# A change to a kernel

A Trainium2 kernel in raw Bass. Each change is traced through the code before it is run; then its result is given, and at the end why.

## The inputs

The reference program's inputs, by name, type and shape:

~~~text
x: float32 [8, 128, 256]
ctx_1024: float32 [8, 128, 128]
g_xattn: float32 [1]
g_ffn: float32 [1]
L0_xattn_Wq: float32 [256, 256]
L0_xattn_bq: float32 [256]
L0_xattn_Wk: float32 [128, 256]
L0_xattn_bk: float32 [256]
L0_xattn_Wv: float32 [128, 256]
L0_xattn_bv: float32 [256]
L0_xattn_Wkv_dca: float32 [128, 512]
L0_xattn_bkv_dca: float32 [512]
L0_xattn_qn_w: float32 [16]
L0_xattn_qn_b: float32 [16]
L0_xattn_kn_w: float32 [16]
L0_xattn_kn_b: float32 [16]
L0_xattn_kn_dca_w: float32 [16]
L0_xattn_kn_dca_b: float32 [16]
L0_xattn_Wo: float32 [256, 256]
L0_xattn_bo: float32 [256]
L0_ffn_W_up: float32 [1024, 256]
L0_ffn_b_up: float32 [1024]
L0_ffn_W_down: float32 [128, 1024]
L0_ffn_b_down: float32 [128]
L0_ffn_W_q: float32 [1024, 128]
L0_ffn_keys: float32 [8, 45, 2, 64]
L0_ffn_down_embed: float32 [2048, 128]
L0_ffn_up_embed: float32 [2048, 256]
~~~

## The kernel

This version passes the check below. Parts that the changes do not touch are left out, as marked.

~~~python
from contextlib import ExitStack
import concourse.bass as bass
from concourse import mybir
def gated_xattn_peer_kernel(
    nc: bass.Bass,
    x: bass.AP,
    x_t: bass.AP,
    y_t: bass.AP,
    gates: bass.AP,
    w_q: bass.AP,
    b_q: bass.AP,
    w_kv: bass.AP,
    b_kv: bass.AP,
    ln_wb: bass.AP,
    w_o: bass.AP,
    b_o: bass.AP,
    w_up_t: bass.AP,
    b_up: bass.AP,
    w_down_t: bass.AP,
    b_down: bass.AP,
    w_ret: bass.AP,
    keys_t: bass.AP,
# ... lines 23 to 26 left out
):
# ... lines 28 to 31 left out
    ALU = mybir.AluOpType
    ACT = mybir.ActivationFunctionType
    X = mybir.AxisListType.X
    P = 128
    B, S, D = x.shape
    DY, KEYS = y_t.shape[1:]
    DCA = 16
    MAIN = KEYS - DCA
    H, HD = 16, D // 16
    G = D // P
    HG = H // G
    DC = w_up_t.shape[1]
    NC = DC // P
    NK = keys_t.shape[2]
    NH, K = 8, 8
    HK = NH * K
    NE = 2048
    EC = NE // P
    PAIRS = P // 2
    QP = 16
    EPS_X, EPS_QK = 1e-5, 1e-6
    SCALE = HD ** -0.5
    ctx = ExitStack()
    with ctx:
        def sb(name, shape, dt=f32):
            return ctx.enter_context(nc.sbuf_tensor(name, shape, dt))
        def ps(name, shape, dt=f32):
            return ctx.enter_context(nc.psum_tensor(name, shape, dt))
        def sem(name):
            return ctx.enter_context(nc.semaphore(name))
# ... lines 62 to 64 left out
        side_mask = sb("side_mask", [P, 2])
# ... lines 66 to 71 left out
        bqkv = sb("bqkv", [P, 3 * D])
# ... lines 73 to 81 left out
        keys_sb = sb("keys_sb", [P, 8, NK])
        simw = sb("simw", [P, 2 * NH * NK])
        down_sb = sb("down_sb", [P, EC, P])
        up_sb = sb("up_sb", [P, EC, D])
# ... lines 86 to 90 left out
        def heads_area(i, h):
            return area[:, i * H * P:(i + 1) * H * P].rearrange("p (h c) -> p h c", h=h)
        def mask_area(i, a):
            return area[:, i * PAIRS * P // 2:(i + 1) * PAIRS * P // 2].bitcast(bf16).rearrange("p (a b) -> p a b", a=a)
# ... lines 95 to 98 left out
        SUM = HD
        o = 4 * H * P
        v_ext = area[:, o:o + B * H * 2 * (HD + 1)].rearrange("p (b h s d) -> p b h s d", b=B, h=H, s=2)
        o += B * H * 2 * (HD + 1)
        bv_side = area[:, o:o + 2 * D].rearrange("p (s n) -> p s n", s=2)
        o += 2 * D
        ctx_part = area[:, o:o + 2 * D].rearrange("p (h s d) -> p h s d", h=H, s=2)
        wq_sb = area2[:, 0:512].rearrange("p (g n) -> p g n", g=G)
# ... lines 107 to 113 left out
        wret_sb = area4[:, 0:1024].rearrange("p (c n) -> p c n", n=P)
# ... lines 115 to 177 left out
        bank = [ps(f"bank{i}", [P, 512]) for i in range(4)]
        wide = ps("wide", [P, 2048])
        bank += [wide[:, i * 512:(i + 1) * 512] for i in range(4)]
        bank = [b[:, :] for b in bank]
        made = {}
        def s(name):
            if name not in made:
                made[name] = ctx.enter_context(nc.semaphore(name))
            return made[name]
        def reuse(eng, name, count):
            if not isinstance(count, int) or count > 0:
                eng.wait_ge(s(name), count)
        def wait_apart(eng, name):
            eng.sem_inc(s(name), 1)
        class Chain:
            def __init__(self, eng, name):
                self.eng, self.sem, self.base, self.n = eng, s(name), 0, 0
            def link(self, ins, meanwhile=None):
                self.n += 1
                ins.then_inc(self.sem, 1)
                if meanwhile:
                    meanwhile()
                self.eng.wait_ge(self.sem, self.base + self.n)
        def steps(eng, body, ahead, chain=None, behind=0):
            for t in range(-ahead, 1 + behind):
                n0 = chain.n if chain else 0
                body(t)
            count = chain.n - n0 if chain else 0
            before = chain.base + chain.n if chain else 0
            with eng.Fori(1 + behind, B - ahead) as t:
                if chain:
                    chain.base, chain.n = t * count + (before - (1 + behind) * count), 0
                body(t)
                assert not chain or chain.n == count
            if chain:
                chain.base, chain.n = before + (B - ahead - 1 - behind) * count, 0
            for t in range(B - ahead, B + behind):
                body(t)
        def there(t):
            return not isinstance(t, int) or 0 <= t < B
        sides = ((0, 0, MAIN), (1, MAIN, KEYS))
        z_bank = (5, 6, 3, 4)
        pair_bank = (5, 6, 7, 5)
        block = ctx.enter_context(nc.Block())
        @block.sync
        def _(sp):
            def load_tile(t):
                reuse(sp, "v_ps", t)
                sp.dma_start(x_tile[:, :, :], x_t[bass.ds(t, 1)].rearrange("a p g n -> (a p) g n")).then_inc(s("tile_in"), 16)
                sp.dma_start(y_main[:, 0:MAIN], y_t[bass.ds(t, 1), :, 0:MAIN].rearrange("a p n -> (a p) n")).then_inc(s("tile_in"), 16)
                sp.dma_start(y_dca[:, MAIN:P], y_t[bass.ds(t, 1), :, MAIN:P].rearrange("a p n -> (a p) n")).then_inc(s("tile_in"), 16)
            sp.dma_start(wq_sb[:, :, :], w_q.rearrange("(g p) n -> p g n", p=P)).then_inc(s("wqkv_in"), 16)
            sp.dma_start(wkv_sb[:, :, :], w_kv.rearrange("a p n -> p a n")).then_inc(s("wqkv_in"), 16)
            sp.dma_start(bqkv[:, 0:D], b_q.unsqueeze(0).broadcast_to([P, D])).then_inc(s("wqkv_in"), 16)
            sp.dma_start(bqkv[0:MAIN, D:3 * D], b_kv[0:1, :].broadcast_to([MAIN, 2 * D])).then_inc(s("wqkv_in"), 16)
            sp.dma_start(bqkv[MAIN:P, D:3 * D], b_kv[1:2, :].broadcast_to([DCA, 2 * D])).then_inc(s("wqkv_in"), 16)
            sp.dma_start(x1[:, :, :], x.rearrange("b p n -> p b n")).then_inc(s("x_in"), 16)
            sp.wait_ge(s("y_zero"), 2)
            load_tile(0)
            sp.dma_start(gate_in[:, :], gates.unsqueeze(0).broadcast_to([P, 2])).then_inc(s("gate_in"), 16)
            sp.dma_start(bo_t[:, :], b_o.unsqueeze(0).broadcast_to([P, D])).then_inc(s("gate_in"), 16)
            sp.dma_start(wb[:, :], ln_wb).then_inc(s("wb_in"), 16)
            sp.dma_start(wo_sb[:, :, :], w_o.rearrange("(g p) n -> p g n", p=P)).then_inc(s("wo_in"), 16)
            sp.dma_start(wup_sb[:, :, :], w_up_t.rearrange("(g p) n -> p g n", p=P)).then_inc(s("ffn_in"), 16)
            sp.dma_start(bup_sb[:, :], b_up).then_inc(s("ffn_in"), 16)
            sp.dma_start(wdown_sb[:, :, :], w_down_t.rearrange("(c p) n -> p c n", p=P)).then_inc(s("ffn_in"), 16)
            sp.dma_start(bdown_sb[:, :], b_down).then_inc(s("ffn_in"), 16)
            sp.dma_start(wret_sb[:, :, :], w_ret.rearrange("(c p) n -> p c n", p=P)).then_inc(s("ret_in"), 16)
            sp.dma_start(keys_sb[:, :, :], keys_t).then_inc(s("ret_in"), 16)
            sp.dma_start(down_sb[:, :, :], down_t.rearrange("p (c r) -> p c r", r=P)).then_inc(s("ret_in"), 16)
            sp.dma_start(up_sb[:, :, :], up.rearrange("(c r) n -> r c n", r=P)).then_inc(s("ret_in"), 16)
            with sp.Fori(1, B) as t:
                load_tile(t)
            def spread_lo(t):
                row = lo_scratch[bass.ds(t, 1)]
                sp.wait_ge(s("lo_ready"), t + 1)
                for side in range(2):
                    sp.dma_start(row[:, :, side, :].rearrange("a j k -> (a j) k"),
                                 lo_bf[side * PAIRS:(side + 1) * PAIRS, :]).then_inc(s("lo_stored"), 16)
                sp.wait_ge(s("lo_stored"), (t + 1) * 32)
                reuse(sp, "pick_r_ready", t)
                sp.dma_start(lo_all[:, :, :].rearrange("p a b -> p (a b)"),
                             row.rearrange("a j s k -> a (j s k)").broadcast_to([P, PAIRS * P])).then_inc(s("lo_all_in"), 16)
            def store(t):
                sp.wait_ge(s("y_ready"), t + 1)
                sp.dma_start(out[bass.ds(t, 1)].rearrange("a p n -> (a p) n"), y_out[:, :]).then_inc(s("y_stored"), 16)
            def experts(t):
                if there(t + 2):
                    spread_lo(t + 2)
                if there(t):
                    store(t)
            steps(sp, experts, 2)
            sp.wait_ge(s("y_stored"), 16 * B)
# ... lines 271 to 294 left out
            pool.tensor_tensor(x1[:, :, :], x1[:, :, :], bo_t[:, :].unsqueeze(1).broadcast_to([P, B, D]), ALU.add).then_inc(s("x1_ready"), 1)
# ... lines 296 to 304 left out
            def rstd_x1(t):
                pool.wait_ge(s("var1_ready"), t + 1)
                reuse(pool, "xn1_ready", t)
                pool.tensor_tensor(rstd1[:, :], var1[:, :], minus_half[:, 0:1], ALU.pow).then_inc(s("rstd1_ready"), 1)
            def attention(t):
                if there(t - 1):
                    rstd_x1(t - 1)
                if there(t + 1):
                    diagonals(t + 1)
# ... lines 314 to 317 left out
        def _(act):
# ... lines 319 to 321 left out
            def squares(t):
                act.wait_ge(s("qk_ready"), t + 1)
                reuse(act, "qk_ss_ready", t)
                act.activation(qk_sq[:, :, :], qk[:, :, :], ACT.Square).then_inc(s("qk_sq_ready"), 1)
# ... lines 326 to 334 left out
            def exps(t):
                for g in range(G):
                    hs = slice(g * HG, (g + 1) * HG)
                    act.wait_ge(s("shifted_ready"), G * t + g + 1)
                    reuse(act, "prob_t_ps", G * t + (g + 1 - G))
                    act.activation(prob[:, hs, :], shifted[:, hs, :], ACT.Exp, scale=SCALE).then_inc(s("prob_ready"), 1)
# ... lines 341 to 347 left out
            def take_ctx(t):
                act.wait_ge(s("ctx_t_ps"), t + 1)
                reuse(act, "attn_ps", t)
                act.activation(ctx_t[:, :, :].rearrange("p g c -> p (g c)"), bank[3][:, 0:D], ACT.Copy).then_inc(s("ctx_t_ready"), 1)
            def take_xn1(t):
                act.wait_ge(s("xn1_t_ps"), t + 1)
                act.activation(xn1_t[:, :, bass.ds(t * P, P)], bank[3][:, 0:D].rearrange("p (g c) -> p g c", c=P),
                               ACT.Copy).then_inc(s("xn1_t_ready"), 1)
            def attention(t):
                if there(t):
                    exps(t)
# ... lines 359 to 362 left out
                if there(t):
                    take_prob(t)
                if there(t - 1):
                    take_xn1(t - 1)
                if there(t):
                    take_ctx(t)
            steps(act, attention, 2, behind=1)
            act.wait_ge(s("ffn_in"), 64)
            act.wait_ge(s("simw_ps"), 2)
            for side in range(2):
                for odd in range(2):
                    act.activation(simw[:, side * NH * NK:(side + 1) * NH * NK].rearrange("p (h o k) -> p h o k", o=2, k=NK)[:, :, odd, :],
                                   bank[3 + side + 2 * odd][:, 0:NH // 2 * NK].rearrange("p (h k) -> p h k", k=NK), ACT.Copy).then_inc(s("simw_ready"), 1)
            def silu_up(t, half):
                reuse(act, "down_ps", t)
                act.wait_ge(s("up_ps"), 2 * t + half + 1)
                for c in range(NC // 2):
                    i = half * NC // 2 + c
                    last = act.activation(h_t[:, i, :], bank[3 + half][:, c * P:(c + 1) * P], ACT.Silu, bias=bup_sb[:, i:i + 1])
                last.then_inc(s("h_t_ready"), 1)
            def take_hp(t):
                act.wait_ge(s("down_ps"), t + 1)
                act.activation(hp_t[:, bass.ds(t * P, P)], bank[2][:, 0:P], ACT.Identity, bias=bdown_sb[:, 0:1]).then_inc(s("hp_ready"), 1)
                reuse(act, "sim_ps", t)
                act.activation(hp[:, :], bank[2][:, 0:P], ACT.Identity, bias=bdown_sb[:, 0:1]).then_inc(s("hp_ready"), 1)
            def part_z(t, part, q):
                left = ("z_ps", "z_rest_ps", "z_low_ps")[part]
                if part == q == 0:
                    reuse(act, "z_sel_ps", 4 * t)
                act.wait_ge(s(left), 4 * t + q + 1)
                act.activation(z_part[:, part, :, 4 * q:4 * q + 4].rearrange("p t c -> p c t"),
                               bank[z_bank[q]].rearrange("p (c t) -> p c t", t=P),
                               ACT.Copy).then_inc(s(("z_top_ready", "z_mid_ready", "z_low_ready")[part]), 1)
            def exp_best(t):
                act.wait_ge(s("bshift_ready"), t + 1)
                reuse(act, "by_token_ready", t)
                act.activation(bexp[:, :, :], bshift[:, :, :], ACT.Exp).then_inc(s("bexp_ready"), 1)
# ... lines 400 to 408 left out
            def tanh_act(t):
                act.wait_ge(s("act_in_ready"), t + 1)
                reuse(act, "wt_hi_ready", t)
                act.activation(act_tanh[:, :], act_in[:, :], ACT.Tanh, scale=0.5).then_inc(s("act_tanh_ready"), 1)
# ... lines 413 to 421 left out
            def numbers(t):
                act.wait_ge(s("part_ready"), t + 1)
                reuse(act, "by_k_ps", t)
                act.activation(by_token[:, 0, :, :], part_u[:, 0:1, :].broadcast_to([P, 2, HK]), ACT.Copy)
                act.activation(by_token[:, 1, 0, :], part_u[:, 1, :], ACT.Copy)
                act.activation(by_token[:, 1, 1, :], part_u[:, 1, :], ACT.Copy, bias=float(EC)).then_inc(s("numbers_ready"), 1)
            def experts(t):
                if there(t + 2):
                    silu_up(t + 2, 0)
                if there(t):
                    tanh_act(t)
                if there(t + 2):
                    silu_up(t + 2, 1)
                if there(t + 1):
                    part_z(t + 1, 0, 0)
                    part_z(t + 1, 0, 1)
                if there(t + 2):
                    take_hp(t + 2)
                if there(t + 1):
                    for part, q in ((1, 0), (1, 1), (0, 2), (2, 0), (2, 1), (0, 3)):
                        part_z(t + 1, part, q)
                    take_by_k(t + 1)
                if there(t):
                    take_wt(t, 0)
                    take_wt(t, 1)
                if there(t + 1):
                    part_z(t + 1, 1, 2)
                    part_z(t + 1, 1, 3)
                if there(t):
                    take_wt(t, 2)
                    take_wt(t, 3)
                if there(t + 1):
                    part_z(t + 1, 2, 2)
                    part_z(t + 1, 2, 3)
                if there(t + 2):
                    exp_best(t + 2)
                    numbers(t + 2)
            steps(act, experts, 2)
        @block.vector
        def _(dve):
            chain = Chain(dve, "dve_step")
            link = chain.link
            dve.wait_ge(s("wqkv_in"), 80)
            tensors = [wq_sb[:, 0, :], wq_sb[:, 1, :], wkv_sb[:, 0, 0:D], wkv_sb[:, 1, 0:D], bqkv[:, 0:D], bqkv[:, D:2 * D]]
            tensors = [a.rearrange("p (h d) -> p h d", d=HD) for a in tensors]
            for i, a in enumerate(tensors):
                last = dve.tensor_reduce(means[:, i, :], a, X, ALU.add)
            link(last)
            link(dve.tensor_scalar(means[:, :, :], means[:, :, :], 1.0 / HD, None, ALU.mult))
            for i, a in enumerate(tensors):
                last = dve.tensor_tensor(a, a, means[:, i, :].unsqueeze(2).broadcast_to([P, H, HD]), ALU.subtract)
            last.then_inc(s("wqk_ready"), 1)
            dve.wait_ge(s("side_mask_ready"), 1)
            for side in range(2):
                dve.tensor_scalar(bv_side[:, side, :], bqkv[:, 2 * D:3 * D], side_mask[:, side:side + 1], None, ALU.mult)
            dve.tensor_copy(v_ext[:, :, :, :, SUM].rearrange("p b h s -> p (b h) s"), side_mask[:, :].unsqueeze(1).broadcast_to([P, B * H, 2]))
            dve.wait_ge(s("mean_ps"), 1)
            for g in range(G):
                last = dve.tensor_tensor(wq_sb[:, g, :], wq_sb[:, g, :], bank[0][:, 0:D], ALU.subtract)
            last.then_inc(s("wq_ready"), 1)
            dve.wait_ge(s("x_in"), 16)
            for t in range(B):
                last = dve.bn_stats(xstat[:, t, :], x1[:, t, :])
            link(last)
            for t in range(B):
                last = dve.bn_aggr(xmv[:, t, :], xstat[:, t, :])
            link(last)
            dve.tensor_scalar(xvar[:, :], xmv[:, :, 1], EPS_X, None, ALU.add).then_inc(s("xvar_ready"), 1)
            dve.wait_ge(s("gate_ready"), 1)
            dve.wait_ge(s("ident_ready"), 1)
            dve.tensor_scalar(minus_ident[:, :], ident[:, :], -1.0, None, ALU.mult).then_inc(s("minus_ident_ready"), 1)
            dve.tensor_scalar(half_gate[:, :], gate[:, 1:2], 0.5, None, ALU.mult)
            dve.tensor_scalar(bo_t[:, :], bo_t[:, :], gate[:, 0:1], None, ALU.mult).then_inc(s("bo_ready"), 1)
            def bias_qkv(t):
                dve.wait_ge(s("qk_ps"), t + 1)
# ... lines 497 to 518 left out
            def norm_qk(t):
                reuse(dve, "qk_t_ps", t)
                dve.tensor_tensor(qkn[:, :, :], qk[:, :, :], root[:, :].unsqueeze(2).broadcast_to([P, 2 * H, HD]),
                                  ALU.mult).then_inc(s("qkn_ready"), 1)
# ... lines 523 to 535 left out
            def take_context(t):
                pv = [bank[1 + g][:, 0:HG * 2 * (HD + 1)].rearrange("p (h s d) -> p h s d", h=HG, s=2) for g in range(G)]
                for g in range(G):
                    dve.wait_ge(s("pv_ps"), G * t + g + 1)
                    last = dve.reciprocal(rsum[:, g * HG:(g + 1) * HG, :], pv[g][:, :, :, SUM])
                link(last)
                for g in range(G):
                    hs = slice(g * HG, (g + 1) * HG)
                    reuse(dve, "ctx_ready", t)
                    last = dve.tensor_tensor(ctx_part[:, hs, :, :], pv[g][:, :, :, 0:HD],
                                             rsum[:, hs, :].unsqueeze(3).broadcast_to([P, HG, 2, HD]), ALU.mult)
                last.then_inc(s("pv_read"), 1)
                dve.wait_ge(s("pv_read"), t + 1)
                reuse(dve, "ctx_t_ps", t)
                dve.tensor_tensor(ctx_sb[:, :].rearrange("p (h d) -> p h d", d=HD), ctx_part[:, :, 0, :], ctx_part[:, :, 1, :],
                                  ALU.add).then_inc(s("ctx_ready"), 1)
            def residual(t):
                row = x1[:, bass.ds(t, 1), :]
                dve.wait_ge(s("attn_ps"), t + 1)
                dve.scalar_tensor_tensor(row, bank[0][:, 0:D].unsqueeze(1), gate[:, 0:1], row, ALU.mult, ALU.add).then_inc(s("x1_done"), 1)
                dve.wait_ge(s("x1_done"), t + 1)
                wait_apart(dve, "dve_passed")
                link(dve.bn_stats(stat1[:, :], row.rearrange("p a n -> p (a n)")))
                wait_apart(dve, "dve_passed")
                link(dve.bn_aggr(mv1[:, :], stat1[:, :]))
                reuse(dve, "rstd1_ready", t)
                dve.tensor_scalar(var1[:, :], mv1[:, 1:2], EPS_X, None, ALU.add).then_inc(s("var1_ready"), 1)
            def norm_x1(t):
                dve.wait_ge(s("rstd1_ready"), t + 1)
                reuse(dve, "xn1_t_ps", t)
                dve.tensor_scalar(xn1[:, :].unsqueeze(1), x1[:, bass.ds(t, 1), :], mv1[:, 0:1], rstd1[:, :], ALU.subtract, ALU.mult).then_inc(s("xn1_ready"), 1)
            def attention(t):
                if there(t):
                    softmax_shift(t)
# ... lines 570 to 575 left out
                if there(t + 2):
                    var_qk(t + 2)
                    norm_qk(t + 2)
                if there(t):
                    take_context(t)
            dve.wait_ge(s("xrstd_ready"), 1)
            dve.wait_ge(s("x1_ready"), 1)
            steps(dve, attention, 2, chain, behind=1)
            def top_keys(t):
                dve.wait_ge(s("sim_ps"), t + 1)
                wait_apart(dve, "dve_passed")
                sims = [bank[side][:, h * NK:(h + 1) * NK] for side in range(2) for h in range(NH)]
                for i, sim in enumerate(sims):
                    last = dve.max(top_v[:, i, :], sim)
                link(last)
                wait_apart(dve, "dve_passed")
                for i, sim in enumerate(sims):
                    last = dve.max_index(top_i[:, i, :], top_v[:, i, :], sim)
                last.then_inc(s("top_ready"), 1)
                dve.tensor_tensor(sums[:, :, :, :], top_v[:, 0:NH, :].unsqueeze(3).broadcast_to([P, NH, K, K]),
                                  top_v[:, NH:2 * NH, :].unsqueeze(2).broadcast_to([P, NH, K, K]), ALU.add)
                dve.wait_ge(s("top_ready"), t + 1)
                link(dve.tensor_copy(top_f[:, :, :], top_i[:, :, :].rearrange("p g a -> p a g")))
                wait_apart(dve, "dve_passed")
            def top_experts(t):
                for h in range(NH):
                    last = dve.max(best[:, h, :], sums[:, h, :, :].rearrange("p a b -> p (a b)"))
                link(last)
                dve.tensor_tensor(bshift[:, :, :], best[:, :, :], best[:, :, 0:1].broadcast_to([P, NH, K]), ALU.subtract).then_inc(s("bshift_ready"), 1)
                for h in range(NH):
                    last = dve.max_index(pick[:, h, :], best[:, h, :], sums[:, h, :, :].rearrange("p a b -> p (a b)"))
                link(last)
                flat = pick[:, :, :].rearrange("p h k -> p (h k)")
                dve.tensor_scalar(pick2[:, 0, :], flat, 3, None, ALU.logical_shift_right)
                link(dve.tensor_scalar(pick2[:, 1, :], flat, K - 1, None, ALU.bitwise_and))
                link(dve.tensor_copy(pick2f[:, :].rearrange("p (k s h) -> p k s h", s=2, h=NH), pick2[:, :, :].rearrange("p s (h k) -> p k s h", k=K)))
                link(dve.tensor_tensor(one_hot[:, :, :], iota8[:, :, :], pick2f[:, :].unsqueeze(1).broadcast_to([P, K, 2 * HK]), ALU.is_equal))
                def sum_exps():
                    dve.wait_ge(s("bexp_ready"), t + 1)
                    dve.tensor_reduce(bsum[:, :], bexp[:, :, :], X, ALU.add)
                def invert_sums():
                    dve.reciprocal(brec[:, :], bsum[:, :])
                def probabilities():
                    reuse(dve, "by_k_ps", t)
                    for side in range(2):
                        last = dve.tensor_tensor(by_token[:, 2, side, :].rearrange("p (h k) -> p h k", k=K), bexp[:, :, :],
                                                 brec[:, :].unsqueeze(2).broadcast_to([P, NH, K]), ALU.mult)
                    last.then_inc(s("by_token_ready"), 1)
                link(dve.tensor_tensor(chosen[:, :, :].rearrange("p a (k g) -> p a k g", k=K), one_hot[:, :, :].rearrange("p a (k g) -> p a k g", k=K),
                                       top_f[:, :, :].unsqueeze(2).broadcast_to([P, K, K, 2 * NH]), ALU.mult))
                sum_exps()
                link(dve.tensor_reduce(side_i[:, :, :, :].rearrange("p k s h -> p (k s h)"), chosen[:, :, :].rearrange("p a x -> p x a"), X, ALU.add))
                invert_sums()
                link(dve.scalar_tensor_tensor(expert_u[:, :].rearrange("p (h k) -> p k h", k=K), side_i[:, :, 0, :], float(NK), side_i[:, :, 1, :],
                                              ALU.mult, ALU.add))
                reuse(dve, "numbers_ready", t)
                dve.tensor_scalar(part_u[:, 0, :], expert_u[:, :], P - 1, None, ALU.bitwise_and)
                dve.tensor_scalar(part_u[:, 1, :], expert_u[:, :], 7, None, ALU.logical_shift_right).then_inc(s("part_ready"), 1)
                probabilities()
                dve.wait_ge(s("part_ready"), t + 1)
                reuse(dve, "lo_stored", 32 * t)
                dve.tensor_copy(lo_bf[:, :], part_u[:, 0, :]).then_inc(s("lo_ready"), 1)
            def mask_rows(t):
                dve.wait_ge(s("lo_all_in"), 16 * (t + 1))
                reuse(dve, "z_sel_ps", 4 * t)
                dve.tensor_scalar(pick_r[:, :, :], lo_all[:, :, :], iota_p[:, 0:1], None, ALU.is_equal).then_inc(s("pick_r_ready"), 1)
            def mask_hi(t):
                dve.wait_ge(s("by_k_ready"), 4 * (t + 1))
                reuse(dve, "wt_hi_ready", t)
                dve.tensor_tensor(pick_hi[:, :, :], lo_hi_k[:, 1:2, :].broadcast_to([P, 2 * EC, PAIRS]), iota_hi[:, :, :],
                                  ALU.is_equal).then_inc(s("pick_hi_ready"), 1)
            def mask_k(t, quarter):
                rows = slice(quarter * P // 4, (quarter + 1) * P // 4)
                reuse(dve, "wt_e_ps", 4 * t)
                last = dve.tensor_tensor(pick_k[:, rows, :], lo_hi_k[:, 0:1, :].broadcast_to([P, P // 4, PAIRS]), iota_lo[:, rows, :], ALU.is_equal)
                if quarter == 3:
                    last.then_inc(s("pick_k_ready"), 1)
            def select_z(t):
                dve.wait_ge(s("pick_hi_ready"), t + 1)
                for q in range(4):
                    dve.wait_ge(s("z_sel_ps"), 4 * t + q + 1)
                    for side in range(2):
                        rows = slice(side * PAIRS, (side + 1) * PAIRS)
                        last = dve.tensor_tensor(z_sel[rows, q * QP:(q + 1) * QP, :],
                                                 bank[pair_bank[q]].rearrange("p (j s c) -> p j s c", s=2, c=EC)[rows, :, side, :],
                                                 pick_hi[rows, side * EC:(side + 1) * EC, q * QP:(q + 1) * QP].rearrange("p c j -> p j c"), ALU.mult)
                    last.then_inc(s("z_sel_read"), 1)
                dve.wait_ge(s("z_sel_read"), 4 * (t + 1))
                link(dve.tensor_reduce(z_k[:, :], z_sel[:, :, :], X, ALU.add))
                dve.tensor_tensor(act_in[:, :], z_k[:, :], prob_k[:, :], ALU.mult).then_inc(s("act_in_ready"), 1)
            def weights(t, meanwhile):
                meanwhile(0)
                dve.wait_ge(s("act_tanh_ready"), t + 1)
                link(dve.scalar_tensor_tensor(wt[:, :], act_tanh[:, :], 1.0, act_in[:, :], ALU.add, ALU.mult), lambda: meanwhile(1))
                link(dve.tensor_copy(wt_part[:, 0, :], wt[:, :]))
                link(dve.tensor_tensor(wt_rest[:, :], wt[:, :], wt_part[:, 0, :], ALU.subtract), lambda: meanwhile(2))
                link(dve.tensor_copy(wt_part[:, 1, :], wt_rest[:, :]))
                reuse(dve, "wt_e_ps", 4 * t)
                link(dve.tensor_tensor(wt_part[:, 2, :], wt_rest[:, :], wt_part[:, 1, :], ALU.subtract), lambda: meanwhile(3))
                for part in range(3):
                    last = dve.tensor_tensor(wt_hi[:, part, :, :], pick_hi[:, :, :],
                                             wt_part[:, part:part + 1, :].broadcast_to([P, 2 * EC, PAIRS]), ALU.mult)
                last.then_inc(s("wt_hi_ready"), 1)
            def finish(t):
                dve.wait_ge(s("out_ps"), t + 1)
                reuse(dve, "y_stored", 16 * t)
                dve.scalar_tensor_tensor(y_out[:, :].unsqueeze(1), bank[2][:, 0:D].unsqueeze(1), half_gate[:, 0:1], x1[:, bass.ds(t, 1), :],
                                         ALU.mult, ALU.add).then_inc(s("y_ready"), 1)
            def experts(t):
                if there(t):
                    select_z(t)
                    weights(t, lambda i: mask_k(t, i))
                if there(t + 1):
                    mask_rows(t + 1)
                    mask_hi(t + 1)
                if there(t + 2):
                    top_keys(t + 2)
                    top_experts(t + 2)
                if there(t):
                    finish(t)
            dve.wait_ge(s("iota_ready"), 1)
            steps(dve, experts, 2, chain)
        @block.tensor
        def _(pe):
            mm = pe.matmul
            def transpose(to, what):
                return pe.transpose(to, what, ident[:, :])
            def qkv(t):
# ... lines 704 to 708 left out
                for i, (to, done) in enumerate(((bank[1][:, D:2 * D], "qk_ps"), (bank[2][:, 0:D], "v_ps"))):
                    cols = slice(i * D, (i + 1) * D)
                    mm(to, y_main[:, :], wkv_sb[:, 0, cols], start=True, stop=False)
                    mm(to, y_dca[:, :], wkv_sb[:, 1, cols], start=False, stop=True).then_inc(s(done), 1)
            def turn_qk(t):
                flat = qkn[:, :, :].rearrange("p h d -> p (h d)")
                pe.wait_ge(s("qkn_ready"), t + 1)
                reuse(pe, "ctx_t_ready", t - 1)
                reuse(pe, "k_t_ready", 2 * t)
                for i in range(2 * G):
                    last = transpose(bank[3][:, i * P:(i + 1) * P], flat[:, i * P:(i + 1) * P])
                last.then_inc(s("qk_t_ps"), 1)
            def scores(t):
                pe.wait_ge(s("q_t_ready"), t + 1)
                for g in range(G):
                    pe.wait_ge(s("k_diag_ready"), G * t + g + 1)
                    reuse(pe, "prob_t_ready", G * t + (g + 1 - G))
                    for half in range(2):
                        last = mm(bank[4 + 2 * g + half], q_t[:, g, :],
                                  k_diag[:, g, half * HG // 2:(half + 1) * HG // 2, :].rearrange("p h c -> p (h c)"), start=True, stop=True)
                    last.then_inc(s("scores_ready"), 1)
# ... lines 730 to 735 left out
            def context(t):
                pe.wait_ge(s("v_ready"), min(t + 3, B) if isinstance(t, int) else t + 3)
                for g in range(G):
                    pe.wait_ge(s("prob_t_ready"), G * t + g + 1)
# ... lines 740 to 743 left out
            def turn_ctx(t):
                pe.wait_ge(s("ctx_ready"), t + 1)
                pe.wait_ge(s("k_t_ready"), 2 * min(t + 2, B) if isinstance(t, int) else 2 * (t + 2))
                reuse(pe, "xn1_t_ready", t)
                for g in range(G):
                    last = transpose(bank[3][:, g * P:(g + 1) * P], ctx_sb[:, g * P:(g + 1) * P])
                last.then_inc(s("ctx_t_ps"), 1)
            def project(t):
                pe.wait_ge(s("ctx_t_ready"), t + 1)
                reuse(pe, "x1_done", t)
                for g in range(G):
                    last = mm(bank[0][:, 0:D], ctx_t[:, g, :], wo_sb[:, g, :], start=g == 0, stop=g == G - 1)
                last.then_inc(s("attn_ps"), 1)
            def turn_xn1(t):
                pe.wait_ge(s("xn1_ready"), t + 1)
                pe.wait_ge(s("k_t_ready"), 2 * min(t + 3, B) if isinstance(t, int) else 2 * (t + 3))
                pe.wait_ge(s("ctx_t_ready"), t + 1)
                for g in range(G):
                    last = transpose(bank[3][:, g * P:(g + 1) * P], xn1[:, g * P:(g + 1) * P])
                last.then_inc(s("xn1_t_ps"), 1)
            def attention(t):
                if there(t + 2):
                    qkv(t + 2)
# ... lines 767 to 779 left out
            pe.wait_ge(s("ident_ready"), 1)
            pe.wait_ge(s("wqk_ready"), 1)
            pe.wait_ge(s("mean_w_ready"), 1)
            for g in range(G):
                last = mm(bank[0][:, 0:D], mean_w[:, :], wq_sb[:, g, :], start=g == 0, stop=g == G - 1)
            last.then_inc(s("mean_ps"), 1)
            pe.wait_ge(s("wq_ready"), 1)
            pe.wait_ge(s("wo_in"), 16)
            steps(pe, attention, 2, behind=1)
            pe.wait_ge(s("ret_in"), 64)
            pe.wait_ge(s("xn1_t_ready"), B)
            for i in range(2 * NH):
                rows = slice(i % 2 * (P // 2), (i % 2 + 1) * (P // 2))
                h = i % NH // 2
                last = mm(bank[3 + i // NH + i % 2 * 2][:, h * NK:(h + 1) * NK], wret_sb[rows, i // 2, :], keys_sb[rows, i // 2, :], start=True, stop=True)
                if i >= 2 * NH - 2:
                    last.then_inc(s("simw_ps"), 1)
            pe.wait_ge(s("ffn_in"), 64)
            pe.wait_ge(s("simw_ready"), 4)
            pe.wait_ge(s("minus_ident_ready"), 1)
            def layer_up(t):
                reuse(pe, "z_low_ready", 4 * (t - 1))
                for half in range(2):
                    for c in range(NC // 2):
                        i = half * NC // 2 + c
                        for d in range(G):
                            last = mm(bank[3 + half][:, c * P:(c + 1) * P], wup_sb[:, d, i * P:(i + 1) * P], xn1_t[:, d, bass.ds(t * P, P)],
                                      start=d == 0, stop=d == G - 1)
                    last.then_inc(s("up_ps"), 1)
# ... lines 809 to 811 left out
                reuse(pe, "y_ready", t - 2)
                for c in range(NC):
                    last = mm(bank[2][:, 0:P], wdown_sb[:, c, :], h_t[:, c, :], start=c == 0, stop=c == NC - 1)
                last.then_inc(s("down_ps"), 1)
            def similarities(t):
                pe.wait_ge(s("hp_ready"), 2 * (t + 1))
                reuse(pe, "top_ready", t)
                for side in range(2):
                    last = mm(bank[side][:, 0:NH * NK], hp[:, :], simw[:, side * NH * NK:(side + 1) * NH * NK], start=True, stop=True)
                last.then_inc(s("sim_ps"), 1)
            def inner(t, q):
                if q == 0:
                    reuse(pe, "z_sel_read", 4 * t)
# ... lines 825 to 832 left out
            def take_off(t, part, q):
                pe.wait_ge(s(("z_top_ready", "z_mid_ready")[part]), 4 * t + q + 1)
                mm(bank[z_bank[q]].rearrange("p (c t) -> p c t", t=P), minus_ident[:, :], z_part[:, part, :, 4 * q:4 * q + 4].rearrange("p t c -> p c t"),
                   start=False, stop=True, skip_group_check=True).then_inc(s(("z_rest_ps", "z_low_ps")[part]), 1)
# ... lines 837 to 844 left out
            def gather(t):
                pe.wait_ge(s("pick_r_ready"), t + 1)
                pe.wait_ge(s("z_low_ready"), 4 * (t + 1))
                reuse(pe, "wt_e_ready", 8 * t)
                for q in range(4):
                    if q == 3:
                        pe.wait_ge(s("z_sel_read"), 4 * t + 1)
                    for j in range(QP):
                        pair = q * QP + j
                        for part in range(3):
                            last = mm(bank[pair_bank[q]][:, j * 2 * EC:(j + 1) * 2 * EC].rearrange("p (s c) -> p s c", c=EC), pick_r[:, pair, :],
                                      z_part[:, part, :, :].rearrange("p (s j) c -> p s j c", s=2)[:, :, pair, :], start=part == 0, stop=part == 2)
                    last.then_inc(s("z_sel_ps"), 1)
# ... lines 858 to 867 left out
                    for part in range(3):
                        last = mm(bank[pair_bank[q]][:, j * 2 * EC:(j + 1) * 2 * EC], pick_k[:, :, pair], wt_hi[:, part, :, pair],
                                  start=part == 0, stop=part == 2)
                last.then_inc(s("wt_e_ps"), 1)
            def combine(t):
                pe.wait_ge(s("wt_e_ready"), 8 * (t + 1))
                pe.wait_ge(s("by_k_ready"), 4 * min(t + 2, B) if isinstance(t, int) else 4 * (t + 2))
                for c in range(EC):
                    last = mm(bank[2][:, 0:D], wt_e[:, c, :], up_sb[:, c, :], start=c == 0, stop=c == EC - 1)
                last.then_inc(s("out_ps"), 1)
            def experts(t):
                if there(t + 2):
                    layer_up(t + 2)
                if there(t + 1):
                    inner(t + 1, 0)
                    inner(t + 1, 1)
                if there(t + 2):
                    layer_down(t + 2)
                if there(t + 1):
                    take_off(t + 1, 0, 0)
                    take_off(t + 1, 0, 1)
                    inner(t + 1, 2)
                if there(t + 2):
                    similarities(t + 2)
                if there(t + 1):
                    take_off(t + 1, 1, 0)
                    take_off(t + 1, 1, 1)
                    inner(t + 1, 3)
                    turn_by_token(t + 1)
                if there(t):
                    scatter(t, 0)
                    scatter(t, 1)
                if there(t + 1):
                    take_off(t + 1, 0, 2)
                    take_off(t + 1, 0, 3)
                if there(t):
                    scatter(t, 2)
                    scatter(t, 3)
                if there(t + 1):
                    take_off(t + 1, 1, 2)
                    take_off(t + 1, 1, 3)
                if there(t):
                    combine(t)
                if there(t + 1):
                    gather(t + 1)
            steps(pe, experts, 2)
def kernel(**inputs):
    import numpy as np
    import concourse.bacc as bacc
    from concourse import mybir as _mybir
    from concourse.bass_utils import run_bass_kernel_spmd
    a = {k.removeprefix("L0_"): np.asarray(v) for k, v in inputs.items()}
    D, H, HD, P, DCA = 256, 16, 16, 128, 16
    def heads_apart(w):
        return w.reshape(*w.shape[:-1], H, 2, HD).swapaxes(-3, -2).reshape(*w.shape[:-1], 2 * D)
    xn = [a["xattn_qn_w"], a["xattn_qn_b"], a["xattn_kn_w"], a["xattn_kn_b"], a["xattn_kn_dca_w"], a["xattn_kn_dca_b"]]
    keys = a["ffn_keys"].transpose(2, 0, 3, 1)
    keys = keys.reshape(8, P, keys.shape[3]).transpose(1, 0, 2)
    laid = {
        "x": a["x"],
        "x_t": a["x"].reshape(8, P, D // P, P).transpose(0, 3, 2, 1),
        "y_t": a["ctx_1024"].swapaxes(1, 2),
        "gates": np.concatenate([a["g_xattn"], a["g_ffn"]]),
        "w_q": a["xattn_Wq"],
        "b_q": a["xattn_bq"],
        "w_kv": np.stack([heads_apart(np.concatenate([a["xattn_Wk"], a["xattn_Wv"]], 1)), a["xattn_Wkv_dca"]]),
        "b_kv": np.stack([heads_apart(np.concatenate([a["xattn_bk"], a["xattn_bv"]])), a["xattn_bkv_dca"]]),
        "ln_wb": np.stack([np.tile(v, P // HD) for v in xn], 1),
        "w_o": a["xattn_Wo"],
        "b_o": a["xattn_bo"],
        "w_up_t": a["ffn_W_up"].T,
        "b_up": a["ffn_b_up"].reshape(-1, P).T,
        "w_down_t": a["ffn_W_down"].T,
        "b_down": a["ffn_b_down"].reshape(P, 1),
        "w_ret": a["ffn_W_q"],
        "keys_t": keys,
        "down_t": a["ffn_down_embed"].T,
        "up": a["ffn_up_embed"],
    }
    nc = bacc.Bacc("TRN2", target_bir_lowering=False, num_devices=1)
    arrays, args = {}, []
    for name, v in laid.items():
        v = np.ascontiguousarray(v)
        arrays[name] = v
        args.append(nc.dram_tensor(name, v.shape, _mybir.dt.from_np(v.dtype), kind="ExternalInput").ap())
    scratch = nc.dram_tensor("lo_scratch", (8, 64, 2, 64), _mybir.dt.bfloat16, kind="Internal").ap()
    out = nc.dram_tensor("out", (8, P, D), _mybir.dt.float32, kind="ExternalOutput").ap()
    gated_xattn_peer_kernel(nc, *args, scratch, out)
    r = run_bass_kernel_spmd(nc, [arrays], core_ids=[0])
    return r.results[0]["out"]
~~~

## The check

Each version is built for the chip and then run in the instruction-level simulator with its race detector on. The run must end, and the outputs must be finite and agree with the reference within bounds. A version can fail by a data race, a semaphore race, a deadlock, NaN or inf, wrong values, a read of memory that it has not written, or a refusal by the build. The simulator fills memory that was never written with NaN and refuses most reads of bytes that still belong to an earlier tile.

## Change 1, to the kernel above

~~~diff
--- before.py
+++ after.py
@@ -198,21 +198,27 @@
                 if meanwhile:
                     meanwhile()
                 self.eng.wait_ge(self.sem, self.base + self.n)
-        def steps(eng, body, ahead, chain=None, behind=0):
-            for t in range(-ahead, 1 + behind):
+        def steps(eng, body, ahead, chain=None, behind=0, first=None, before={}):
+            def step(t):
+                if t in before:
+                    before[t]()
                 n0 = chain.n if chain else 0
                 body(t)
-            count = chain.n - n0 if chain else 0
-            before = chain.base + chain.n if chain else 0
+                return chain.n - n0 if chain else 0
+            for t in range(-ahead if first is None else first, 1 + behind):
+                count = step(t)
+            done = chain.base + chain.n if chain else 0
             with eng.Fori(1 + behind, B - ahead) as t:
                 if chain:
-                    chain.base, chain.n = t * count + (before - (1 + behind) * count), 0
+                    chain.base, chain.n = t * count + (done - (1 + behind) * count), 0
                 body(t)
                 assert not chain or chain.n == count
             if chain:
-                chain.base, chain.n = before + (B - ahead - 1 - behind) * count, 0
+                chain.base, chain.n = done + (B - ahead - 1 - behind) * count, 0
             for t in range(B - ahead, B + behind):
-                body(t)
+                step(t)
+        def at(t, *which):
+            return isinstance(t, int) and t in which
         def there(t):
             return not isinstance(t, int) or 0 <= t < B
         sides = ((0, 0, MAIN), (1, MAIN, KEYS))
@@ -237,16 +243,20 @@
             sp.dma_start(gate_in[:, :], gates.unsqueeze(0).broadcast_to([P, 2])).then_inc(s("gate_in"), 16)
             sp.dma_start(bo_t[:, :], b_o.unsqueeze(0).broadcast_to([P, D])).then_inc(s("gate_in"), 16)
             sp.dma_start(wb[:, :], ln_wb).then_inc(s("wb_in"), 16)
+            sp.dma_start(wret_sb[:, :, :], w_ret.rearrange("(c p) n -> p c n", p=P)).then_inc(s("ret_in"), 16)
+            sp.dma_start(keys_sb[:, :, :], keys_t).then_inc(s("ret_in"), 16)
+            load_tile(1)
             sp.dma_start(wo_sb[:, :, :], w_o.rearrange("(g p) n -> p g n", p=P)).then_inc(s("wo_in"), 16)
+            load_tile(2)
             sp.dma_start(wup_sb[:, :, :], w_up_t.rearrange("(g p) n -> p g n", p=P)).then_inc(s("ffn_in"), 16)
             sp.dma_start(bup_sb[:, :], b_up).then_inc(s("ffn_in"), 16)
             sp.dma_start(wdown_sb[:, :, :], w_down_t.rearrange("(c p) n -> p c n", p=P)).then_inc(s("ffn_in"), 16)
             sp.dma_start(bdown_sb[:, :], b_down).then_inc(s("ffn_in"), 16)
-            sp.dma_start(wret_sb[:, :, :], w_ret.rearrange("(c p) n -> p c n", p=P)).then_inc(s("ret_in"), 16)
-            sp.dma_start(keys_sb[:, :, :], keys_t).then_inc(s("ret_in"), 16)
-            sp.dma_start(down_sb[:, :, :], down_t.rearrange("p (c r) -> p c r", r=P)).then_inc(s("ret_in"), 16)
-            sp.dma_start(up_sb[:, :, :], up.rearrange("(c r) n -> r c n", r=P)).then_inc(s("ret_in"), 16)
-            with sp.Fori(1, B) as t:
+            load_tile(3)
+            sp.dma_start(down_sb[:, :, :], down_t.rearrange("p (c r) -> p c r", r=P)).then_inc(s("experts_in"), 16)
+            load_tile(4)
+            sp.dma_start(up_sb[:, :, :], up.rearrange("(c r) n -> r c n", r=P)).then_inc(s("experts_in"), 16)
+            with sp.Fori(5, B) as t:
                 load_tile(t)
             def spread_lo(t):
                 row = lo_scratch[bass.ds(t, 1)]
@@ -366,14 +376,15 @@
                     take_xn1(t - 1)
                 if there(t):
                     take_ctx(t)
-            steps(act, attention, 2, behind=1)
-            act.wait_ge(s("ffn_in"), 64)
-            act.wait_ge(s("simw_ps"), 2)
-            for side in range(2):
-                for odd in range(2):
-                    act.activation(simw[:, side * NH * NK:(side + 1) * NH * NK].rearrange("p (h o k) -> p h o k", o=2, k=NK)[:, :, odd, :],
-                                   bank[3 + side + 2 * odd][:, 0:NH // 2 * NK].rearrange("p (h k) -> p h k", k=NK), ACT.Copy).then_inc(s("simw_ready"), 1)
+            def take_simw():
+                act.wait_ge(s("simw_ps"), 2)
+                for side in range(2):
+                    for odd in range(2):
+                        act.activation(simw[:, side * NH * NK:(side + 1) * NH * NK].rearrange("p (h o k) -> p h o k", o=2, k=NK)[:, :, odd, :],
+                                       bank[4 + side + 2 * odd][:, 0:NH // 2 * NK].rearrange("p (h k) -> p h k", k=NK), ACT.Copy).then_inc(s("simw_ready"), 1)
             def silu_up(t, half):
+                if half == 0 and at(t, 0):
+                    act.wait_ge(s("ffn_in"), 64)
                 reuse(act, "down_ps", t)
                 act.wait_ge(s("up_ps"), 2 * t + half + 1)
                 for c in range(NC // 2):
@@ -437,6 +448,9 @@
                     part_z(t + 1, 0, 1)
                 if there(t + 2):
                     take_hp(t + 2)
+                if at(t, -1):
+                    exp_best(0)
+                    numbers(0)
                 if there(t + 1):
                     for part, q in ((1, 0), (1, 1), (0, 2), (2, 0), (2, 1), (0, 3)):
                         part_z(t + 1, part, q)
@@ -453,10 +467,11 @@
                 if there(t + 1):
                     part_z(t + 1, 2, 2)
                     part_z(t + 1, 2, 3)
-                if there(t + 2):
+                if there(t + 2) and not at(t, -2):
                     exp_best(t + 2)
                     numbers(t + 2)
-            steps(act, experts, 2)
+            steps(act, attention, 2, behind=1, before={-1: take_simw, B: lambda: experts(-2)})
+            steps(act, experts, 2, first=-1)
         @block.vector
         def _(dve):
             chain = Chain(dve, "dve_step")
@@ -471,14 +486,6 @@
             for i, a in enumerate(tensors):
                 last = dve.tensor_tensor(a, a, means[:, i, :].unsqueeze(2).broadcast_to([P, H, HD]), ALU.subtract)
             last.then_inc(s("wqk_ready"), 1)
-            dve.wait_ge(s("side_mask_ready"), 1)
-            for side in range(2):
-                dve.tensor_scalar(bv_side[:, side, :], bqkv[:, 2 * D:3 * D], side_mask[:, side:side + 1], None, ALU.mult)
-            dve.tensor_copy(v_ext[:, :, :, :, SUM].rearrange("p b h s -> p (b h) s"), side_mask[:, :].unsqueeze(1).broadcast_to([P, B * H, 2]))
-            dve.wait_ge(s("mean_ps"), 1)
-            for g in range(G):
-                last = dve.tensor_tensor(wq_sb[:, g, :], wq_sb[:, g, :], bank[0][:, 0:D], ALU.subtract)
-            last.then_inc(s("wq_ready"), 1)
             dve.wait_ge(s("x_in"), 16)
             for t in range(B):
                 last = dve.bn_stats(xstat[:, t, :], x1[:, t, :])
@@ -487,6 +494,14 @@
                 last = dve.bn_aggr(xmv[:, t, :], xstat[:, t, :])
             link(last)
             dve.tensor_scalar(xvar[:, :], xmv[:, :, 1], EPS_X, None, ALU.add).then_inc(s("xvar_ready"), 1)
+            dve.wait_ge(s("mean_ps"), 1)
+            for g in range(G):
+                last = dve.tensor_tensor(wq_sb[:, g, :], wq_sb[:, g, :], bank[0][:, 0:D], ALU.subtract)
+            last.then_inc(s("wq_ready"), 1)
+            dve.wait_ge(s("side_mask_ready"), 1)
+            for side in range(2):
+                dve.tensor_scalar(bv_side[:, side, :], bqkv[:, 2 * D:3 * D], side_mask[:, side:side + 1], None, ALU.mult)
+            link(dve.tensor_copy(v_ext[:, :, :, :, SUM].rearrange("p b h s -> p (b h) s"), side_mask[:, :].unsqueeze(1).broadcast_to([P, B * H, 2])))
             dve.wait_ge(s("gate_ready"), 1)
             dve.wait_ge(s("ident_ready"), 1)
             dve.tensor_scalar(minus_ident[:, :], ident[:, :], -1.0, None, ALU.mult).then_inc(s("minus_ident_ready"), 1)
@@ -551,6 +566,8 @@
                                   ALU.add).then_inc(s("ctx_ready"), 1)
             def residual(t):
                 row = x1[:, bass.ds(t, 1), :]
+                if at(t, 0):
+                    dve.wait_ge(s("x1_ready"), 1)
                 dve.wait_ge(s("attn_ps"), t + 1)
                 dve.scalar_tensor_tensor(row, bank[0][:, 0:D].unsqueeze(1), gate[:, 0:1], row, ALU.mult, ALU.add).then_inc(s("x1_done"), 1)
                 dve.wait_ge(s("x1_done"), t + 1)
@@ -579,7 +596,6 @@
                 if there(t):
                     take_context(t)
             dve.wait_ge(s("xrstd_ready"), 1)
-            dve.wait_ge(s("x1_ready"), 1)
             steps(dve, attention, 2, chain, behind=1)
             def top_keys(t):
                 dve.wait_ge(s("sim_ps"), t + 1)
@@ -685,14 +701,20 @@
                 if there(t):
                     select_z(t)
                     weights(t, lambda i: mask_k(t, i))
-                if there(t + 1):
+                if there(t + 1) and not at(t, -1):
                     mask_rows(t + 1)
                     mask_hi(t + 1)
                 if there(t + 2):
                     top_keys(t + 2)
                     top_experts(t + 2)
-                if there(t):
+                if at(t, -1):
+                    mask_rows(0)
+                    mask_hi(0)
+                if at(t, B - 1):
+                    finish(t - 1)
+                if there(t) and not at(t, B - 2):
                     finish(t)
+            dve.wait_ge(s("xn1_t_ps"), B)
             dve.wait_ge(s("iota_ready"), 1)
             steps(dve, experts, 2, chain)
         @block.tensor
@@ -720,6 +742,8 @@
                 last.then_inc(s("qk_t_ps"), 1)
             def scores(t):
                 pe.wait_ge(s("q_t_ready"), t + 1)
+                if at(t, 0):
+                    pe.wait_ge(s("simw_ready"), 4)
                 for g in range(G):
                     pe.wait_ge(s("k_diag_ready"), G * t + g + 1)
                     reuse(pe, "prob_t_ready", G * t + (g + 1 - G))
@@ -749,6 +773,8 @@
                     last = transpose(bank[3][:, g * P:(g + 1) * P], ctx_sb[:, g * P:(g + 1) * P])
                 last.then_inc(s("ctx_t_ps"), 1)
             def project(t):
+                if at(t, 0):
+                    pe.wait_ge(s("wo_in"), 16)
                 pe.wait_ge(s("ctx_t_ready"), t + 1)
                 reuse(pe, "x1_done", t)
                 for g in range(G):
@@ -783,21 +809,18 @@
             for g in range(G):
                 last = mm(bank[0][:, 0:D], mean_w[:, :], wq_sb[:, g, :], start=g == 0, stop=g == G - 1)
             last.then_inc(s("mean_ps"), 1)
-            pe.wait_ge(s("wq_ready"), 1)
-            pe.wait_ge(s("wo_in"), 16)
-            steps(pe, attention, 2, behind=1)
-            pe.wait_ge(s("ret_in"), 64)
-            pe.wait_ge(s("xn1_t_ready"), B)
-            for i in range(2 * NH):
-                rows = slice(i % 2 * (P // 2), (i % 2 + 1) * (P // 2))
-                h = i % NH // 2
-                last = mm(bank[3 + i // NH + i % 2 * 2][:, h * NK:(h + 1) * NK], wret_sb[rows, i // 2, :], keys_sb[rows, i // 2, :], start=True, stop=True)
-                if i >= 2 * NH - 2:
-                    last.then_inc(s("simw_ps"), 1)
-            pe.wait_ge(s("ffn_in"), 64)
-            pe.wait_ge(s("simw_ready"), 4)
-            pe.wait_ge(s("minus_ident_ready"), 1)
+            def fold_keys():
+                pe.wait_ge(s("ret_in"), 32)
+                for i in range(2 * NH):
+                    rows = slice(i % 2 * (P // 2), (i % 2 + 1) * (P // 2))
+                    h = i % NH // 2
+                    last = mm(bank[4 + i // NH + i % 2 * 2][:, h * NK:(h + 1) * NK], wret_sb[rows, i // 2, :], keys_sb[rows, i // 2, :], start=True, stop=True)
+                    if i >= 2 * NH - 2:
+                        last.then_inc(s("simw_ps"), 1)
             def layer_up(t):
+                if at(t, 0):
+                    pe.wait_ge(s("ffn_in"), 64)
+                    pe.wait_ge(s("xn1_t_ready"), 1)
                 reuse(pe, "z_low_ready", 4 * (t - 1))
                 for half in range(2):
                     for c in range(NC // 2):
@@ -815,6 +838,8 @@
                 last.then_inc(s("down_ps"), 1)
             def similarities(t):
                 pe.wait_ge(s("hp_ready"), 2 * (t + 1))
+                if at(t, 0):
+                    pe.wait_ge(s("x1_done"), B)
                 reuse(pe, "top_ready", t)
                 for side in range(2):
                     last = mm(bank[side][:, 0:NH * NK], hp[:, :], simw[:, side * NH * NK:(side + 1) * NH * NK], start=True, stop=True)
@@ -871,6 +896,7 @@
                 last.then_inc(s("wt_e_ps"), 1)
             def combine(t):
                 pe.wait_ge(s("wt_e_ready"), 8 * (t + 1))
+                reuse(pe, "y_ready", t)
                 pe.wait_ge(s("by_k_ready"), 4 * min(t + 2, B) if isinstance(t, int) else 4 * (t + 2))
                 for c in range(EC):
                     last = mm(bank[2][:, 0:D], wt_e[:, c, :], up_sb[:, c, :], start=c == 0, stop=c == EC - 1)
@@ -906,11 +932,18 @@
                 if there(t + 1):
                     take_off(t + 1, 1, 2)
                     take_off(t + 1, 1, 3)
-                if there(t):
+                if there(t) and there(t + 2):
                     combine(t)
                 if there(t + 1):
                     gather(t + 1)
-            steps(pe, experts, 2)
+                if there(t) and not there(t + 2):
+                    combine(t)
+            pe.wait_ge(s("wq_ready"), 1)
+            steps(pe, attention, 2, behind=1, before={-1: fold_keys, B: lambda: experts(-2)})
+            pe.wait_ge(s("experts_in"), 32)
+            pe.wait_ge(s("xn1_t_ready"), B)
+            pe.wait_ge(s("minus_ident_ready"), 1)
+            steps(pe, experts, 2, first=-1)
 def kernel(**inputs):
     import numpy as np
     import concourse.bacc as bacc
~~~

### Trace

1. Hunks in order.
- `steps` gains `first`, `before` and `step`, and `at` is new.
- SP: wret and keys (`ret_in`, now 32) move up. `load_tile(1..4)` are interleaved with the weights. down and up move to `experts_in`. The loop is `Fori(5, B)`.
- ACT: `take_simw` reads banks 4 to 7 instead of 3 to 6. `silu_up` waits `ffn_in`. `exp_best(0)`/`numbers(0)` move from step -2 to step -1. `experts(-2)` runs before attention(8).
- DVE: the preamble is reordered and the `v_ext` copy is linked. The `x1_ready` wait moves into `residual(0)`. `mask_rows(0)`/`mask_hi(0)` move later, and `finish(6)` moves into step 7. `xn1_t_ps` >= B is waited on first.
- PE: `simw_ready` in `scores(0)`, `wo_in` in `project(0)`, and `fold_keys` before attention(-1). `layer_up(0)` and `similarities(0)` get waits. `combine` waits `y_ready`, and `combine(6)`, `combine(7)` follow the gather.

2. `steps` arithmetic, with B=8. Attention runs -2..1 statically, then Fori 2..5, then 6, 7, 8. `before[B]` therefore fires just ahead of body(8). Experts on ACT and PE run -1, 0, then 1..5, then 6, 7. DVE keeps -2. The chain uses `done` where it used `before`: base for t is `done + (t - 1 - behind) * count`. Every `at` test is false for a loop register, so the link count stays the same. Is `count` taken from a full body? The last static trip is 0 or 1, a full body among the printed calls, and the assert checks it.

3. SP order. `load_tile(1)` waits `v_ps` >= 1, from qkv(0) in PE attention(-2). By then wq, wkv, biases, x, gate, wb, wret and keys are queued. PE `fold_keys` needs `ret_in` >= 32, exactly two DMAs of 16, both before `load_tile(1)`. `load_tile(2)` needs qkv(1), after `fold_keys`. `load_tile(3)` needs qkv(2), first in attention(0), and `load_tile(4)` needs qkv(3), first in attention(1). Project(0) needs `wo_in`, queued before `load_tile(2)`. `ffn_in` 64 is queued before `load_tile(3)`. `experts_in` 32 follows `load_tile(4)` and is waited on after attention. No cycle appears. Each tile load still waits for the preceding tile's v matmul, so buffers and the `tile_in` count behave as before.

4. `fold_keys` banks. Even i writes bank `4 + i//8`, odd i writes `6 + i//8`, so rows 0-63 use banks 4, 5 and rows 64-127 use 6, 7. Do two row tiles meet in one bank? They never do, which is what the tiling warning asks. ACT reads `bank[4 + side + 2 * odd]`, the same map. `simw_ps` is incremented by i=14 and i=15, and matmuls complete in program order, so the value 2 covers all of them. `scores(0)` writes banks 4 to 7 only after `simw_ready` 4.

5. DVE preamble. xstat and xmv remain linked before their readers. The wq subtraction still follows `mean_ps`, and PE waits `wq_ready` before attention. `bv_side` is written before the linked copy, and the DVE queue is strict FIFO, so its later readers are covered. Who now guards x1 against the pool's bias addition? `residual(0)` waits `x1_ready` before the first printed read-write of a row after the statistics. Static step 1 is where tile 0 would be reached as t-1. `bo_ready` still comes after the linked statistics reads.

6. `experts(-2)` on PE before attention(8). `layer_up(0)` writes bank 3. Its earlier users are `turn_xn1(6)`, covered because `turn_ctx(7)` waits `xn1_t_ready` 7, and `turn_ctx(7)`, read by `take_ctx(7)`. `project(7)` waits `ctx_t_ready` 8, which closes this if it runs in attention(7). Lines 767 to 779, which hold that call, are left out. The same placement matters for `similarities(0)`, which waits `x1_done` 8, hence `attn_ps` 8. Were `project(7)` in attention(8), it would be a hang. The printed lines do not show that. ACT's `take_ctx(t)` at the end of step t fits project in step t. DVE's `residual(7)` belongs to its own attention(8), and nothing printed there needs PE's attention(8).

7. Remaining banks there. Banks 1 and 2 held the pv results of tile 7. `ctx_ready` 8 comes after their reads, and `turn_ctx(7)` waits on it. Bank 4 last held the transposed probabilities of tile 7, copied by ACT before `context(7)`, which waits `prob_t_ready`. Bank 0 is guarded by `x1_done` 8. Afterwards `turn_xn1(7)` writes bank 3. `silu_up(0,0)` has read it by then, since `similarities(0)` waited `hp_ready` 2, issued behind both silu halves in ACT's FIFO and fed by `down_ps`. The operand `xn1_t` for tile 0 is covered by `xn1_t_ready` 1, and later tiles are covered by the wait for B.

8. ACT `experts(-2)`: `silu_up(0,0)`, `silu_up(0,1)`, `take_hp(0)`. It leaves out `exp_best(0)`, so it needs nothing from DVE's expert phase. Then `take_xn1(7)` lets PE finish. DVE waits `xn1_t_ps` 8, then runs `top_keys(0)` with `sim_ps` 1. `sum_exps` waits `bexp_ready` 1. ACT experts(-1) gives it after `take_hp(1)`, whose needs are `down_ps` 2 and `sim_ps` 1. PE reaches both without DVE's probabilities. `numbers(0)` follows `part_ready` 1. No cycle.

9. DVE step -1: `top_experts(1)` waits `bexp_ready` 2, from ACT's end of step -1, after `part_z(0,2,3)`, needing PE `take_off(0,1,3)`. That stands before `gather(0)`. Gather(0) waits `pick_r_ready` 1, now issued after `top_experts(1)`. SP `spread_lo(1)` stores after `lo_ready` 2, then waits `pick_r_ready` 1 before overwriting `lo_all`. `mask_rows(0)` needs only `lo_all_in` 16. The `lo_stored` 32 needed by `top_experts(1)` comes from `spread_lo(0)`. All of these advance.

10. Tail. PE step 6: gather(7), then combine(6). Gather(7) q=3 waits `z_sel_read` 29, from DVE select_z(7) in step 7. Can DVE get there with `out_ps` at 6? `not at(t, B - 2)` skips finish(6), so it can. DVE step 7 does select_z, weights, then finish(6) on `out_ps` 7, then finish(7). combine(7) waits `y_ready` 7, given by finish(6), so bank 2 is not overwritten early. For middle t=3, combine(3) waits `y_ready` 3, given by finish(2). `take_wt(7)` overwriting `wt_e` after combine(6): scatter(7) follows combine(6) on PE in order, so its `wt_e_ps` covers the reads, assuming the unseen `take_wt` waits on it.

11. SBUF aliases. wret was loaded without a guard before too. `simw` is its own tensor. Where `h_t`, `hp` and the tables lie is left out, as is the pool's `iota_ready` increment. At `experts(-2)` the DVE attention work left is residual and norm on x1 and xn1, and DVE's expert writes wait `xn1_t_ps` 8.

12. Weighing. No printed line gives a fault. The riskiest access is `layer_up(0)` on bank 3 with the `x1_done` 8 wait behind it, closed by `pe.wait_ge(s("ctx_t_ready"), t + 1)` in project(7) if that sits in attention(7). The forecast is a pass. A hang from that unseen placement is the main alternative.

Verdict before the run: it passes the check (chance of passing: 73 in 100).

### Result

The version passed the check.

## Why change 1 passed

A near version failed with a data race:

~~~text
PsumBankConflict: PSUM bank conflict (core 0): PE WRITE(bank3) and the earlier Activation READ(bank3) both use PSUM bank 3, partitions 0-31, and nothing orders them: the earlier instruction is Activation instruction #3 and engine PE is only synchronized with Activation instructions through #2.
Prior Instruction I-267 : ACT Activation wait:S[simw_ps]>=2 out=[dt.float32@simw_set:[[720, 128], [90, 4], [1, 45]]] in=[dt.float32@bank3_set:[[512, 128], [1, 180]], 0, 1, 0] func=ActivationFunctionType.Copy  update:S[simw_ready]++1
[cut]
~~~

From that version to this one:

~~~diff
--- before.py
+++ after.py
@@ -382,5 +382,5 @@
                     for odd in range(2):
                         act.activation(simw[:, side * NH * NK:(side + 1) * NH * NK].rearrange("p (h o k) -> p h o k", o=2, k=NK)[:, :, odd, :],
-                                       bank[3 + side + 2 * odd][:, 0:NH // 2 * NK].rearrange("p (h k) -> p h k", k=NK), ACT.Copy).then_inc(s("simw_ready"), 1)
+                                       bank[4 + side + 2 * odd][:, 0:NH // 2 * NK].rearrange("p (h k) -> p h k", k=NK), ACT.Copy).then_inc(s("simw_ready"), 1)
             def silu_up(t, half):
                 if half == 0 and at(t, 0):
@@ -743,4 +743,6 @@
             def scores(t):
                 pe.wait_ge(s("q_t_ready"), t + 1)
+                if at(t, 0):
+                    pe.wait_ge(s("simw_ready"), 4)
                 for g in range(G):
                     pe.wait_ge(s("k_diag_ready"), G * t + g + 1)
@@ -813,5 +815,5 @@
                     rows = slice(i % 2 * (P // 2), (i % 2 + 1) * (P // 2))
                     h = i % NH // 2
-                    last = mm(bank[3 + i // NH + i % 2 * 2][:, h * NK:(h + 1) * NK], wret_sb[rows, i // 2, :], keys_sb[rows, i // 2, :], start=True, stop=True)
+                    last = mm(bank[4 + i // NH + i % 2 * 2][:, h * NK:(h + 1) * NK], wret_sb[rows, i // 2, :], keys_sb[rows, i // 2, :], start=True, stop=True)
                     if i >= 2 * NH - 2:
                         last.then_inc(s("simw_ps"), 1)
@@ -838,5 +840,5 @@
                 pe.wait_ge(s("hp_ready"), 2 * (t + 1))
                 if at(t, 0):
-                    pe.wait_ge(s("simw_ready"), 4)
+                    pe.wait_ge(s("x1_done"), B)
                 reuse(pe, "top_ready", t)
                 for side in range(2):
~~~

The weakest place is the PSUM used by `fold_keys`, now run before attention(-1). Its results sit in PSUM until `take_simw` copies them, and attention goes on using the banks.

In the near version both used `bank[3 + ...]`, banks 3 to 6, and PE waited `simw_ready` 4 only in `similarities(0)`, far later. The message names Activation's `simw` copy reading bank 3 and a PE write of bank 3, with PE synchronized only through Activation #2. The PE instruction is cut off. It is likely a transpose of `turn_qk`, whose `reuse` waits are empty for tile 0.

This version folds into `bank[4 + i // NH + i % 2 * 2]`, banks 4 to 7, and copies from the same four. Bank 3 is no longer involved. The next printed attention writer of 4 to 7 is `scores`, and `pe.wait_ge(s("simw_ready"), 4)` at tile 0 holds it until all four copies are done. `similarities(0)` comes later on PE, so it needs no second wait for `simw`. Its new `x1_done` 8 guards bank 0 against `residual(7)`; the near version lacked it too, a further likely race that its message does not report.

The first kernel folded after attention, behind `xn1_t_ready` B, and waited `simw_ready` 4 before the experts.

Rule, from message and PSUM page: different engines' accesses to one bank and quadrant must be ordered.

On a chip. No chip run of this version is shown, and a pass in the simulator leaves that open.

The trace in hindsight. Step 4 decided it: matching bank maps and `scores(0)` behind `simw_ready` 4. Step 7 closed bank 0 with `x1_done` 8. 

Step 4 did not say why bank 3 had to be left, and step 12 ranked `layer_up(0)` as riskiest instead. Step 6 rested on left-out lines for `project(7)`; the pass rules out the hang it feared. Steps 5, 10 and 11 also leaned on unseen parts (where `residual(0)` is called, `take_wt`, the aliases), and the result settles these only for the simulator.

To carry over. When a PSUM computation moves ahead of a phase, list each of its banks with the next writer in that phase, and find the wait on the last reader before that write, above all at tile 0 where `reuse` waits for nothing.
